# A change to a kernel

A Trainium2 kernel in raw Bass. Each change is traced through the code before it is run; then its result is given, and at the end why.

## The inputs

From the reference program:

~~~python
kernel_name = 'mk_macaron_d1_jaxref_r4_be4fd2'
~~~

The reference program's inputs, by name, type and shape:

~~~text
L0_attn_x: float32 [2, 4096, 256]
L0_attn_Wq: float32 [256, 256]
L0_attn_Wk: float32 [256, 256]
L0_attn_Wv: float32 [256, 256]
L0_attn_Wb: float32 [256, 4]
L0_attn_conv_q_w: float32 [256, 1, 4]
L0_attn_conv_k_w: float32 [256, 1, 4]
L0_attn_conv_v_w: float32 [256, 1, 4]
L0_attn_rms_w: float32 [64]
L0_attn_Wo: float32 [256, 256]
L0_ffn_gate_w: float32 [256, 8]
L0_ffn_w1: float32 [8, 256, 128]
L0_ffn_w2: float32 [8, 128, 256]
L0_ffn_w3: float32 [8, 256, 128]
~~~

## The kernel

This version passes the check below. Parts that the changes do not touch are left out, as marked.

~~~python
from contextlib import ExitStack
import concourse.bass as bass
from concourse import mybir
ACT = mybir.ActivationFunctionType
ALU = mybir.AluOpType
AX = mybir.AxisListType
F32 = mybir.dt.float32
F32R = mybir.dt.float32r
F16 = mybir.dt.float16
I32 = mybir.dt.int32
B, L, D = 2, 4096, 256
EPS = 1e-5
ROW = 264
NSB = 8
NHB = 2 * NSB
GROUPS = [[[0], [1], [2, 3], [4, 5], [6, 7]],
          [[0, 1], [2, 3], [4, 5], [6], [7]]]
NTM, TM = 16, 39
COST = {
    "z": 0.165, "ab": 0.107, "y": 0.43, "htr": 0.107, "gpm": 0.18, "kqs": 0.32, "tr": 0.1, "sm": 0.11, "pt": 0.07, "otr": 0.16,
    "vtr": 0.165, "wo": 0.58, "tok": 0.055, "lgm": 0.055, "rk": 0.05, "am": 0.035, "m21": 0.055, "ktr": 0.11, "prepp": 0.2,
    "nb": 0.07, "ab2": 0.16, "act": 0.52, "bt": 0.16, "gd": 0.16, "hi": 0.31, "hth": 0.26, "kt": 0.26, "mb": 0.16, "mba": 0.26, "o2": 0.52,
    "oev": 0.48, "oth": 0.48, "prepa": 0.78, "sa": 0.25, "sl": 0.2, "sqs": 0.52, "ssa": 0.26, "t0": 0.57, "yc": 0.48, "xna": 0.49,
    "cv": 0.66, "h": 0.26, "htl": 0.33, "lan": 0.3, "lge": 0.16, "ln": 0.25, "lo": 0.33, "mbv": 0.33, "ms": 0.34, "on": 0.6, "otl": 0.6,
    "pm": 0.33, "prep": 0.4, "r": 0.17, "r2": 0.33, "res": 0.66, "scal": 0.09, "ssv": 0.33, "sv": 0.26, "vt": 0.6,
    "halo": 0.2, "kap": 2.9, "lanz": 0.9, "lop": 0.62, "mbd": 0.7, "rs": 0.96, "rso": 1.6, "zero": 0.3, "const": 0.2,
}
class Sem:
    def __init__(self, handle, name):
        self.handle, self.name, self.count, self.owner, self.times = handle, name, 0, None, {0: 0.0}
    def now(self):
        return (self, self.count)
class Queue:
    moving = 0.0
    def __init__(self, name, cost, late):
        self.late = late
        self.name, self.cost, self.ops, self.reached, self.clock = name, cost, [], {}, 0.0
    def wait(self, *tokens):
        for sem, val in tokens:
            self.clock = max(self.clock, sem.times[val])
            if self.reached.get(sem, 0) < val:
                self.reached[sem] = val
                self.ops.append((None, sem, val))
    def op(self, fn, sem, cost=None, inc=1):
        if inc == 1:
            assert sem.owner in (None, self.name)
            sem.owner = self.name
        self.clock += COST.get(sem.name, self.cost) if cost is None else cost
        sem.count += inc
        sem.times[sem.count] = self.clock + self.late
        self.ops.append((fn, sem, inc))
        return (sem, sem.count)
    def dma(self, fn, sem, hold=0.73, cost=None, lead=0.65, tail=0.95):
        tok = self.op(fn, sem, cost, 16)
        Queue.moving = max(Queue.moving, self.clock + lead) + hold
        sem.times[sem.count] = Queue.moving + tail
        return tok
    def turn(self, fn, sem, hold, cost):
        return self.dma(fn, sem, hold, cost, 0.15)
    def run(self, eng):
        for fn, sem, val in self.ops:
            if fn is None:
                eng.wait_ge(sem.handle, val)
            else:
                ins = fn(eng)
                if sem is not None:
                    ins.then_inc(sem.handle, val)
class Banks:
    def __init__(self):
        self.free, self.kept = [], {}
    def give(self, bank, *read):
        for key, (b, tokens) in self.kept.items():
            if b is bank:
                tokens[key] = read
                del self.kept[key]
                return
        self.free.append((bank, read))
    def keep(self, bank, key, tokens):
        for i, (b, read) in enumerate(self.free):
            if b is bank:
                del self.free[i]
                tokens[key] = read
                return
        self.kept[key] = (bank, tokens)
class Work:
    def __init__(self, tokens, banks):
        self.tokens, self.banks, self.live = tokens, banks, []
    def go(self, strand, slack=0.0):
        self.live.append([strand, slack, next(strand)])
    def found(self, deps):
# ... lines 91 to 105 left out
    def run(self):
        while self.live:
# ... lines 108 to 120 left out
            if best is None:
                raise RuntimeError(f"no step can go on: {[(s[0].__name__, [d for d in s[2][1] if d and isinstance(d[0], str) and d not in self.tokens]) for s in self.live]}")
            _, s, toks = best
            eng = s[2][0]
            eng.wait(*toks)
            try:
                s[2] = s[0].send(self.banks.free.pop(0)[0] if len(s[2]) > 2 else None)
            except StopIteration:
                self.live.remove(s)
class Region:
    def __init__(self, tensor, size):
        self.t, self.size, self.off = tensor, size, 0
    def take(self, shape, dt=F32):
        n = 1
        for s in shape[1:]:
            n *= s
        words = (n * (2 if dt == F16 else 4) + 3) // 4
        words = (words + 7) // 8 * 8
        a = self.t[:, self.off:self.off + words]
        self.off += words
        assert self.off <= self.size, (self.off, self.size)
        if dt != F32:
            a = a.bitcast(dt)
        a = a[:, 0:n]
        if len(shape) > 2:
            names = " ".join(f"a{i}" for i in range(len(shape) - 1))
            a = a.rearrange(f"p ({names}) -> p {names}", **{f"a{i}": s for i, s in enumerate(shape[1:])})
        return a
def halves(group):
    return [h for s in group for h in (2 * s, 2 * s + 1)]
def group_of(ph, h):
    for g, grp in enumerate(GROUPS[ph]):
        if h // 2 in grp:
            return g, halves(grp).index(h)
def macaron(nc, x, Wq, Wk, Wv, Wb, cqw, ckw, cvw, rms_w, Wo, gate_w, w1, w2, w3, out):
    ctx = ExitStack()
    sems = {}
    def S(name):
        if name not in sems:
            sems[name] = Sem(ctx.enter_context(nc.semaphore(name)), name)
        return sems[name]
    dram = lambda name, shape, dt=F32: nc.dram_tensor(name, shape, dt, kind="Internal").ap()
    PE, AC, VE, PO, SP = (
        Queue(n, c, late) for n, c, late in (("pe", 0.1, 0.2), ("act", 0.3, 0.15), ("dve", 0.3, 0.13), ("pool", 1.04, 0.15), ("sp", 0.48, 0)))
    flat2 = lambda a: a.rearrange("p a b -> p (a b)")
    flat3 = lambda a: a.rearrange("p a b c -> p (a b c)")
    x1d, x2d = dram("x1d", [B, L, D]), dram("x2d", [B, L, D])
    XS = [dram(f"xs{i}", [TM * 128, ROW]) for i in range(4)]
    YD = [dram(f"yd{i}", [TM * 128, D]) for i in range(5)]
    w13d = [dram(f"w13d{i}", [128, 4096], F16) for i in range(2)]
    def region(name, words):
        return Region(ctx.enter_context(nc.sbuf_tensor(name, [128, words], F32)), words)
    ZC, ZR, ZX, ZY = region("zc", 6288), region("zr", 7480), region("zx", 23840), region("zy", 15520)
    bank_t = [ctx.enter_context(nc.psum_tensor(f"bk{i}", [128, 512], F32)) for i in range(4)]
    ZB = ctx.enter_context(nc.psum_tensor("zb", [128, 2, 512], F32))
    KQB = ctx.enter_context(nc.psum_tensor("kqb", [128, 512], F32))
    SBK = ctx.enter_context(nc.psum_tensor("sbk", [128, 512], F32))
    banks = Banks()
    kqb_b, sbk_b, zb_b = KQB[:, :], SBK[:, :], [ZB[:, b, :] for b in range(2)]
    for b in [t[:, :] for t in bank_t] + [kqb_b, sbk_b] + zb_b:
        banks.give(b)
    T = {}
    work = Work(T, banks)
    go = work.go
    BANK = True
    ident = ZC.take([128, 128])
    tri16 = ZC.take([128, 128], F16)
    ones16 = ZC.take([128, 128], F16)
    trilp = ZC.take([128, 64])
    bmask = ZC.take([128, 2, 32])
    hsel = ZC.take([128, 2])
    half = ZC.take([128, 2])
    iT = ZC.take([128, 40])
    rev8 = ZC.take([128, 8])
    tri9 = ZC.take([128, 9, 8])
    WA = [ZC.take([128, 2, 3, 256], F16) for _ in range(2)]
    WO = ZC.take([128, 2, 256])
    BW = [ZC.take([128, 2, 4], F16) for _ in range(2)]
    GW = [ZC.take([128, 2, 8], F16) for _ in range(2)]
    cw = ZC.take([128, 3, 2, 4])
    amax, scl, usc = (ZC.take([128, 8]) for _ in range(3))
    am8, ubh = (ZC.take([128, 1]) for _ in range(2))
    amd = ZC.take([128, 8])
    slot = [ZC.take([128, 2, NTM], I32) for _ in range(10)]
    tab = [ZC.take([128, 40], I32) for _ in range(10)]
    ett = [ZC.take([128, 40]) for _ in range(10)]
    xg = [ZC.take([128, 4, 256]) for _ in range(2)]
    zrow = ZC.take([128, ROW])
    rows = ZR.take([128, NTM, ROW])
    rows16 = rows.bitcast(F16)
    xT = [ZR.take([128, 4, 128], F16) for _ in range(4)]
    lg = [ZR.take([128, NTM, 8]) for _ in range(2)]
    RT = {n: ZR.take([128, NTM, 8]) for n in ("d", "oh1", "oh2", "x", "sl", "w")}
    RM = {n: ZR.take([128, NTM]) for n in ("m1", "r", "m2", "sum", "rc")}
    slotf = ZR.take([128, 2, NTM])
    mask = ZR.take([128, NTM + 1, 8], F16)
    cnt_i = ZR.take([128, 8], I32)
    tl8 = ZR.take([128, 8])
    ts9 = ZR.take([128, 9])
    ts9p = ZR.take([128, 9, 8])
    cmp7 = ZR.take([128, TM, 7])
    def norm_buffers(Z):
        return {"st": [Z.take([128, 6]) for _ in range(4)], "mv": [Z.take([128, 4, 2]) for _ in range(2)],
                "ve": [Z.take([128, 4]) for _ in range(2)], "rs": [Z.take([128, 4]) for _ in range(2)],
                "nb": [Z.take([128, 4]) for _ in range(2)], "xn": [Z.take([128, 256]) for _ in range(2)]}
    NB = {"r": norm_buffers(ZR)}
    def expert_buffers(Z):
        eb = {}
        eb["W13"] = [Z.take([128, 2, 8, 256], F16) for _ in range(2)]
        eb["W2"] = Z.take([128, 8, 256])
        eb["xe"] = [Z.take([128, 4, 256], F16) for _ in range(4)]
        eb["sr"] = [Z.take([128, TM, 8]) for _ in range(2)]
        eb["oneh"] = Z.take([128, TM, 8])
# ... lines 234 to 237 left out
        eb["ys"] = [Z.take([128, 4, 256]) for _ in range(2)]
        return eb
    EB = [expert_buffers(ZY)]
    ZY.off = 0
    EB.append(expert_buffers(ZX))
    zx_experts = ZX.off
    ZX.off = 0
    wst = ZX.take([128, 2, 8, 256])
    ast = ZX.take([128, 2, 4, 256])
    gst = ZX.take([128, 2, 8])
    bst = ZX.take([128, 2, 4])
    cwr = ZX.take([128, 3, 2, 4])
    rmc = ZX.take([128, 1])
    iota_i = ZX.take([128, 128], I32)
    iota_f = ZX.take([128, 128])
    onesrow = ZX.take([128, 128])
    ZX.off = 0
    KQ, Vt, PM, epr = ([None] * 4 for _ in range(4))
    def half_block(Z, i):
        KQ[i] = Z.take([128, 2, 2, 4, 2, 64])
        Vt[i] = Z.take([128, 2, 2, 256])
        PM[i] = Z.take([128, 4, 4, 64])
        epr[i] = Z.take([128, 4, 4])
    for i in (0, 1):
        half_block(ZX, i)
    NB["a"] = norm_buffers(ZX)
    xrow = [ZX.take([128, 512], F16) for _ in range(4)]
    xnT = [ZX.take([128, 4, 2, 272], F16) for _ in range(2)]
    tz = [ZX.take([128, 2, 256]) for _ in range(2)]
    sq = [ZX.take([128, 2, 256]) for _ in range(3)]
    Vc = [ZX.take([128, 2, 256]) for _ in range(2)]
    bet, kap, gam = (ZX.take([128, 4, 4]) for _ in range(3))
    ssk = ZX.take([128, 4, 4])
    gp = ZX.take([128, 8, 2, 2])
    gl = ZX.take([128, 32])
    Gd = ZX.take([128, 32, 32])
    Ll = ZX.take([128, 32, 32])
    Ml = ZX.take([128, 32, 32])
    tl = ZX.take([128, 256])
    assert ZX.off >= zx_experts
    Go = [ZX.take([128, 8, 4, 32]) for _ in range(2)]
    off = ZX.off
    Mx = ZX.take([128, 32, 32])
    MT = ZX.take([128, 32, 32])
    AB = ZX.take([128, 4, 32])
    MB = [ZX.take([128, 4, 64]) for _ in range(2)]
    xq = [ZX.t[:, off + 1024 * i:off + 1024 * i + 1024].rearrange("p (n d) -> p n d", n=4) for i in range(2)]
    for i in (2, 3):
        half_block(ZY, i)
    SS = ZY.take([128, 4, 128])
    Rb = [ZY.take([128, 4, 64]) for _ in range(2)]
    mB = ZY.take([128, 4, 128])
    KT = [ZY.take([128, 4, 64]) for _ in range(2)]
    Ot = [ZY.take([128, 2, 256]) for _ in range(2)]
    o2 = ZY.take([128, 2, 256])
    ms = ZY.take([128, 8])
    mse, rso = ([ZY.take([128, 8]) for _ in range(2)] for _ in range(2))
    oT = [ZY.take([128, 4, 128]) for _ in range(2)]
    xres = [ZY.take([128, 2, 256]) for _ in range(4)]
    def const(fn):
        PO.wait(S("const").now())
        return PO.op(fn, S("const"))
    const(lambda e: e.memset(zrow, 0.0))
    T["zrow",] = const(lambda e: e.memset(half[:, 1:2], -0.5))
    const(lambda e: e.memset(half[:, 0:1], 0.5))
    const(lambda e: e.iota(iota_i, [[1, 128]], base=0, channel_multiplier=-1))
    const(lambda e: e.tensor_copy(iota_f, iota_i))
    const(lambda e: e.tensor_scalar(ident, iota_f, 0.0, None, op0=ALU.is_equal))
    T["ident",] = const(lambda e: e.memset(onesrow, 1.0))
    def constants():
        yield PO, [("ident",)]
        const(lambda e: e.tensor_scalar(tri16, iota_f, 0.0, None, op0=ALU.is_gt))
        const(lambda e: e.memset(ones16, 1.0))
        for q in range(2):
            const(lambda e, q=q: e.tensor_scalar(
                trilp[64 * q:64 * q + 64, :], iota_f[64 * q:64 * q + 64, 64 * q:64 * q + 64], 0.0, None, op0=ALU.is_ge))
        const(lambda e: e.iota(iota_i[:, 0:40], [[1, 40]], base=0, channel_multiplier=0))
        const(lambda e: e.tensor_copy(iT, iota_i[:, 0:40]))
        t = const(lambda e: e.tensor_scalar(rev8, iT[:, 0:8], -1.0, 8.0, op0=ALU.mult, op1=ALU.add))
        VE.wait(t)
        T["tri9",] = VE.op(lambda e: e.tensor_tensor(
# ... lines 319 to 323 left out
        for q in range(2):
            T["const",] = const(lambda e, q=q: e.memset(hsel[64 * q:64 * q + 64, q:q + 1], 1.0))
        PO.wait(T["const",])
    def table():
        yield AC, [("zrow",)]
        T["table",] = AC.op(lambda e: e.activation(ubh, half[:, 1:2], ACT.Silu), S("table"))
    def loads():
# ... lines 331 to 353 left out
        for i in (2, 3):
            yield SP, [("o", 8 * i)]
            yield from zero_rows(i, 0, 39)
    def zero_rows(i, t0, t1):
        yield SP, [("zrow",)]
        T["zero", i, t0] = SP.dma(lambda e: e.dma_start(
            XS[i].rearrange("(t p) c -> p t c", p=128)[:, t0:t1, :], zrow.unsqueeze(1).to_broadcast([128, t1 - t0, ROW])), S(f"zero{i}{t0}"), 0.37 * (t1 - t0))
    def vprep(fn, *w):
        VE.wait(S("prep").now(), *w)
        return VE.op(fn, S("prep"))
    def aprep(fn, *w):
        AC.wait(*w)
        return AC.op(fn, S("prepa"))
    def scales(c0, c1):
        n = c1 - c0
        bk = yield PE, [S("prep").now(), ("ident",)], BANK
# ... lines 370 to 382 left out
        vprep(lambda e: e.tensor_scalar(ui, ai, float(10 << 23), None, op0=ALU.subtract))
    def split16(hi, lo, src, col, *w):
        yield AC, [S("prep").now(), *w]
        th = aprep(lambda e: e.activation(hi, src, ACT.Copy, scale=scl[:, col:col + 1]))
        yield VE, [th]
        T["split", col] = vprep(lambda e: e.scalar_tensor_tensor(lo, src, scl[:, col:col + 1], hi, op0=ALU.mult, op1=ALU.subtract))
# ... lines 389 to 401 left out
        for kk in range(2):
# ... lines 403 to 422 left out
    def save():
        eb = EB[0]
        yield SP, [("w13", 0), ("y", 40)]
        for i in range(2):
            T["wsave",] = SP.dma(lambda e, i=i: e.dma_start(w13d[i], flat3(eb["W13"][i])), S("wsave"), 2.9)
    NORM = {"r0": (VE, AC, VE), "r1": (AC, AC, PO), "a": (AC, AC, PO)}
    def norm(tag, n, src, toks, finish):
        nb = NB[tag]
        mv, ve, rs = (nb[k][n % 2] for k in ("mv", "ve", "rs"))
        yield VE, list(toks) + ([T["agg", tag]] if ("agg", tag) in T else [])
        for li in range(4):
            t = VE.op(lambda e, li=li: e.bn_stats(nb["st"][li], src[li]), S("ln"), 0.33)
        yield VE, [t] + ([("nf", tag, n - 2)] if n > 1 else [])
        for li in range(4):
            t = T["agg", tag] = VE.op(lambda e, li=li: e.bn_aggr(mv[:, li, :], nb["st"][li]), S("ln"), 0.1)
        yield VE, [t]
        t = VE.op(lambda e: e.tensor_scalar(ve, mv[:, :, 1], EPS, None, op0=ALU.add), S("ln"), 0.07)
        yield PO, [t, ("zrow",)]
        T["rs", tag, n] = PO.op(lambda e: e.tensor_tensor(rs, ve, half[:, 1:2].to_broadcast([128, 4]), op=ALU.pow), S("rs"))
        yield VE, [("rs", tag, n)]
        T["nb", tag, n] = VE.op(lambda e: e.scalar_tensor_tensor(nb["nb"][n % 2], mv[:, :, 0], -1.0, rs, op0=ALU.mult, op1=ALU.mult), S("nb"))
        for li in range(4):
            go(finish(li))
    def norm_rows(tag, n, li, src, hi, lo, free):
        nb = NB[tag]
        mv, rs = (nb[k][n % 2] for k in ("mv", "rs"))
        i = 4 * n + li
        xn = nb["xn"][i % 2]
        by_x, by_hi, by_lo = NORM[tag if tag == "a" else f"r{n // NHB}"]
        yield by_x, [("rs", tag, n), ("nb", tag, n)] + ([("row", tag, i - 2)] if i > 1 else [])
        if by_x is VE:
            tn = VE.op(lambda e: e.tensor_scalar(xn, src, mv[:, li, 0:1], rs[:, li:li + 1], op0=ALU.subtract, op1=ALU.mult), S("ln"), 0.32)
        else:
            tn = AC.op(lambda e: e.activation(xn, src, ACT.Identity, scale=rs[:, li:li + 1], bias=nb["nb"][n % 2][:, li:li + 1]), S("xna"))
        T.setdefault(("nf_", tag, n), []).append(tn)
        if len(T["nf_", tag, n]) == 4:
            T["nf", tag, n] = tuple(T["nf_", tag, n])
        yield by_hi, [tn] + free
        if by_hi is AC:
            th = AC.op(lambda e: e.activation(hi, xn, ACT.Copy), S("hi"))
        else:
            th = VE.op(lambda e: e.tensor_copy(hi, xn), S("hiv"), 0.2)
        yield by_lo, [th, tn] + free
        if by_lo is VE:
            to = VE.op(lambda e: e.tensor_tensor(lo, xn, hi, op=ALU.subtract), S("lo"))
        else:
            to = PO.op(lambda e: e.tensor_tensor(lo, xn, hi, op=ALU.subtract), S("lop"))
        T["row", tag, i] = (th, to)
    def xq_loads():
        for h in range(NHB):
            yield SP, [("nf", "r", h - 2)] if h > 1 else []
            for b in range(2):
                T["xq", h] = SP.dma(lambda e, h=h, b=b: e.dma_start(
                    xq[h % 2][:, b::2, :], x[b, 256 * h:256 * h + 256, :].rearrange("(j p) d -> p j d", p=128)), S(f"xq{h % 2}"))
    def route_front(ph, h, src, toks):
        n = NHB * ph + h
        g, q = group_of(ph, h)
        gn = 5 * ph + g
        def finish(li):
            i = 4 * (n % 4) + li
            z = (4 * n + li) % 4
            yield from norm_rows("r", n, li, src[li], rows16[:, i, 0:256], rows16[:, i, 256:512], [("scat", n - 4)] if n > 3 else [])
            yield SP, list(T["row", "r", 4 * n + li]) + ([("xT", n - 1)] if n else [])
            T["xTl", n, li] = SP.turn(lambda e: e.dma_start_transpose(xT[z], rows16[:, i, 0:512]), S(f"xT{z}"), 0.45, 1.18)
        yield from norm("r", n, src, toks, finish)
        go(route_logits(n, g, q, gn))
    def route_logits(n, g, q, gn):
        bk = yield PE, [("gate",)] + [("xTl", n, li) for li in range(4)], BANK
        for li in range(4):
            for j, (a, w) in enumerate(((0, 0), (2, 0), (0, 1))):
                for kk in range(2):
                    t = PE.op(lambda e, a=a, w=w, kk=kk, li=li, j=j: e.matmul(
                        bk[:, 8 * li:8 * li + 8], xT[li][:, a + kk, :], GW[w][:, kk, :],
                        start=(j == 0 and kk == 0), stop=(j == 2 and kk == 1)), S("lgm"))
        T["xT", n] = t
        yield VE, [t] + ([("lgf", gn - 2)] if gn > 1 else [])
        T["lg", n] = VE.op(lambda e: e.tensor_scalar(flat2(lg[gn % 2][:, 4 * q:4 * q + 4, :]), bk[:, 0:32], usc[:, 0:1], None, op0=ALU.mult), S("lge"))
        banks.give(bk, T["lg", n])
    def route_fronts():
        for h in range(NHB):
            yield from route_front(0, h, [xq[h % 2][:, li, :] for li in range(4)], [("xq", h)])
        for h in range(NHB):
            yield from route_front(1, h, [xres[(2 * h + li // 2) % 4][:, li % 2, :] for li in range(4)], [("x2", 2 * h), ("x2", 2 * h + 1)])
    def route_tops():
        for ph in range(2):
            for g, grp in enumerate(GROUPS[ph]):
                hs = halves(grp)
                nt = 4 * len(hs)
                n0 = NHB * ph + hs[0]
                r0 = 4 * (n0 % 4)
                NS = 2 * nt + 7
                gi = 5 * ph + g
                yield from route_top(ph, g, gi, nt, n0, r0, NS)
    def route_top(ph, g, gi, nt, n0, r0, NS):
        LG = lg[gi % 2][:, 0:nt, :]
        R = {k: a[:, 0:nt, :] for k, a in RT.items()}
        M = {k: a[:, 0:nt] for k, a in RM.items()}
# ... lines 520 to 528 left out
        tx = v(lambda e: e.tensor_scalar(R["x"], R["x"], 1.0, None, op0=ALU.subtract))
        def silu():
            yield AC, [tx]
            T["sl", gi] = AC.op(lambda e: e.activation(R["sl"], R["x"], ACT.Silu), S("sl"))
# ... lines 533 to 556 left out
        bk = yield PE, [t, ("const",)], BANK
# ... lines 558 to 606 left out
    def scatters():
        for ph in range(2):
            for g, grp in enumerate(GROUPS[ph]):
                gi = 5 * ph + g
                hs = halves(grp)
                NS = 8 * len(hs) + 7
# ... lines 613 to 630 left out
    for ph in range(2):
        for g, grp in enumerate(GROUPS[ph]):
            NS = 16 * len(grp) + 7
# ... lines 634 to 674 left out
    def expert_up(ph):
        eb = EB[ph]
        r0, ld = 8, 0
        for u, (p_, g, t, n, NS) in enumerate(pairs):
# ... lines 679 to 684 left out
                def ld(e, t=t, r0=r0, gi=gi, NS=NS):
                    if not regs:
                        regs.extend(e.alloc_register(f"expert{j}") for j in range(16))
                    m = min(8, NS - t)
                    return e.load(regs[r0:r0 + m], tab[gi][0:1, t:t + m])
# ... lines 690 to 692 left out
            for m in range(n):
                for j, (a, w) in enumerate(((0, 0), (2, 0), (0, 1))):
                    for kk in range(2):
                        def mm(e, m=m, j=j, a=a, w=w, kk=kk, u=u, bk=bk, r=r0 + t % 8 + m):
                            if j == 0 and kk == 0:
                                vals[u][m] = e.snap(regs[r], min_val=0, max_val=7 * 256)
                            wv = eb["W13"][w][:, kk, :, :].rearrange("p e h -> p (e h)")[:, bass.ds(vals[u][m], 256)]
                            return e.matmul(bk[:, 256 * m:256 * m + 256], eb["xe"][u % 4][:, a + kk, 128 * m:128 * m + 128], wv,
                                            start=(j == 0 and kk == 0), stop=(j == 2 and kk == 1))
# ... lines 702 to 705 left out
        _, g, t, n, NS = pairs[u]
# ... lines 707 to 719 left out
    def expert_turn(ph):
        eb = EB[ph]
        for u, (p_, g, t, n, NS) in enumerate(pairs):
            if p_ != ph:
                continue
            bk = yield PE, [("h", u), ("ident",)] + ([("y", u - 2)] if u > 1 else []), BANK
            for m in range(n):
                tt = PE.op(lambda e, m=m, u=u, bk=bk: e.transpose(bk[:, 128 * m:128 * m + 128], eb["hh"][u % 2][:, m, :], ident), S("htr"))
            T["tr", u] = tt
            go(expert_parts(ph, u, n, bk, tt))
    def expert_parts(ph, u, n, bk, tt):
        hT = flat2(EB[ph]["hT"][u % 2])[:, 0:128 * n]
        yield AC, [tt] + ([("y", u - 2)] if u > 1 else [])
        T["hT", u] = AC.op(lambda e: e.activation(hT, bk[:, 0:128 * n], ACT.Copy), S("hth"))
        banks.give(bk, T["hT", u])
# ... lines 735 to 741 left out
                def mm(e, m=m, u=u, bk=bk):
                    wv = eb["W2"].rearrange("p e h -> p (e h)")[:, bass.ds(vals[u][m], 256)]
                    return e.matmul(bk[:, 256 * m:256 * m + 256], eb["hT"][u % 2][:, m, :], wv, start=True, stop=True)
# ... lines 745 to 747 left out
    def expert_out(ph, u, bk, ty):
        _, g, t, n, NS = pairs[u]
# ... lines 750 to 752 left out
        yield AC, [ty] + ([("ysf", k - 2)] if k > 1 else [])
        ty = AC.op(lambda e: e.activation(flat2(ys)[:, 256 * m0:256 * (m0 + n)], bk[:, 0:256 * n], ACT.Copy, scale=0.5), S("yc"))
        banks.give(bk, ty)
        if m0 + n == 4 or t + n == NS:
            t0 = t - m0
            yield SP, [ty] + ([("g", 0, h) for h in halves(GROUPS[0][g])] if ph else [])
            T["ysf", k] = SP.dma(lambda e: e.dma_start(
                YD[g][128 * t0:128 * (t + n), :].rearrange("(n q) d -> q n d", q=128), ys[:, 0:m0 + n, :]), S(f"ys{k % 2}"), 1.46)
            if t + n == NS:
                T["yd", ph, g] = (T["ysf", k], T["ysf", k - 1])
                if u == half_pairs - 1:
                    T["zy",] = tuple(S(n).now() for n in ("ab", "sa", "h", "htr", "hth", "y", "yc", "sv")) + T["yd", ph, g] + (T["wsave",],)
    def gathers(ph, source, sink):
        for h in range(NHB):
            n = NHB * ph + h
            k = n % 2
            g, q = group_of(ph, h)
# ... lines 770 to 772 left out
            if n > 1:
                free = [("xgs", n - 2)] + ([("nf", "a", n - 2)] if n - 2 < NHB else [])
            yield SP, free + ([("x2s", 2 * h), ("x2s", 2 * h + 1)] if ph else [("yd", ph, g)])
            for b in range(2):
# ... lines 777 to 779 left out
            for c in range(2):
                for li in range(4):
                    yield PO, [tx, ("slot", ph, g), ("yd", ph, g), t.get(li)]
                    t[li] = PO.dma(lambda e, li=li, c=c, k=k, gi=gi, q=q, yd=yd: e.indirect_dma_start(
                        xg[k][:, li, :], None, yd, bass.IndirectOffsetOnAxis(ap=slot[gi][:, c, 4 * q + li:4 * q + li + 1], axis=0),
                        compute_op=ALU.add), S(f"g{c}{k}{li}"), 0.37)
                    if c:
                        T["gt", n, li] = t[li]
            T["g", ph, h] = tuple(t.values())
            go(gather_store(n, k, h, sink, tuple(t.values())))
    def gather_store(n, k, h, sink, toks):
        yield SP, toks
        for b in range(2):
            t = SP.dma(lambda e, b=b: e.dma_start(
                sink[b, 256 * h:256 * h + 256, :].rearrange("(j p) d -> p j d", p=128), xg[k][:, b::2, :]), S(f"xs{k}"))
        T["xgs", n] = t
    def slot_free(h):
        return [("zy",)] if h in (2, 3) else []
    def attention_start():
        yield PO, [("wa",), ("const",)]
        T["zx",] = T["wa",]
        for p in range(2):
            T["xnT0",] = PO.op(lambda e, p=p: e.memset(xnT[p][:, :, :, 0:16], 0.0), S("zero"))
        for i, b in enumerate(zb_b):
            banks.keep(b, ("zb", i), T)
    def norms():
        for h in range(NHB):
            p = h % 2
            order = [(b, j) for b in range(2) for j in range(2)]
            def finish(i, h=h, p=p):
                b, j = order[i]
                yield from norm_rows("a", h, i, src[i], xrow[i][:, 0:256], xrow[i][:, 256:512], [("xnTl", h - 1, i)] if h else [])
                yield SP, (list(T["row", "a", 4 * h + i]) + ([("proj", h - 2)] if h > 1 else [])
                           + [("halo", h - 1) if h else ("xnT0",)])
                T["xnTl", h, i] = SP.turn(lambda e: e.dma_start_transpose(
                    xnT[p][:, :, b, 16 + 128 * j:144 + 128 * j], xrow[i]), S(f"xnT{4 * p + i}"), 0.45, 1.18)
            src = [xg[p][:, 2 * j + b, :] for b, j in order]
            yield from norm("a", h, src, [("gt", h, 2 * j + b) for b, j in order] + ([("zx",)] if h == 0 else []), finish)
            if h:
                yield PO, [("xnTl", h - 1, i) for i in range(4)] + ([("proj", h - 2)] if h > 1 else []) + [("xnT0",)]
                T["halo", h] = PO.op(lambda e, p=p: e.tensor_copy(xnT[p][:, :, :, 13:16], xnT[1 - p][:, :, :, 269:272]), S("halo"))
            else:
                T["halo", h] = T["xnT0",]
    def projections():
        n = 0
        for h in range(NHB):
            p = h % 2
            for w, hp in ((0, 0), (0, 1), (1, 0), (1, 1), (2, 0), (2, 1)):
                yield PE, ([("xnTl", h, i) for i in range(4)] + [("halo", h), ("wa",), ("zb", 0), ("zb", 1)]
                           + ([("cv", n - 1)] if n else []))
                for b in range(2):
                    for j, (a, ww) in enumerate(((0, 0), (2, 0), (0, 1))):
                        for kk in range(2):
                            t = PE.op(lambda e, b=b, j=j, a=a, ww=ww, kk=kk, w=w, hp=hp, p=p: e.matmul(
                                ZB[:, b, 0:259], WA[ww][:, kk, w, 128 * hp:128 * hp + 128], xnT[p][:, a + kk, b, 13:272],
                                start=(j == 0 and kk == 0), stop=(j == 2 and kk == 1)), S("z"))
                go(convolve(h, w, hp, n, t))
                n += 1
            go(squares(h, t))
            T["projz", h] = t
    def convolve(h, w, hp, n, t):
        s4 = h % 4
        tb = tz[n % 2]
        yield AC, [t, ("wa",)] + ([("silu", n - 2)] if n > 1 else [("zx",)])
        t = AC.op(lambda e: e.activation(tb, ZB[:, :, 0:256], ACT.Copy, scale=cw[:, w, hp, 0:1]), S("t0"))
        for q in range(1, 4):
            yield VE, [t]
            t = VE.op(lambda e, q=q: e.scalar_tensor_tensor(tb, ZB[:, :, q:q + 256], cw[:, w, hp, q:q + 1], tb, op0=ALU.mult, op1=ALU.add), S("cv"))
        T["cv", n] = t
        if w < 2:
            dst = KQ[s4][:, hp, :, :, w, :]
            i = (2 * w + hp) % 3
            yield AC, [t] + ([("chunk", 4 * (h - 4) + 3)] if h > 3 else slot_free(h))
            t = T["silu", n] = T["kq", h, w, hp] = AC.op(lambda e: e.activation(dst, tb.rearrange("p b (c s) -> p b c s", c=4), ACT.Silu), S("act"))
            before = (h - 1, 2 * w + hp + 3) if 2 * w + hp < 2 and h else (h, 2 * w + hp - 3)
            before = {0: ("ssq", h - 1, 1), 1: ("ssq", h - 1, 0), 2: ("ssq", h - 1, 1), 3: ("ssq", h, 0)}[2 * w + hp]
            yield AC, [t] + ([before] if before[1] >= 0 else [])
            T["sq", h, w, hp] = AC.op(lambda e: e.activation(sq[i].rearrange("p b (c s) -> p b c s", c=4), dst, ACT.Square), S("sqs"))
        else:
            yield AC, [t] + ([("vtr", h - 1)] if h else [])
            T["silu", n] = T["vc", h, hp] = AC.op(lambda e: e.activation(Vc[hp], tb, ACT.Silu), S("act"))
    def squares(h, tz_):
        p, s4 = h % 2, h % 4
        def sums(w, bk):
            for i in range(4):
                b, j = divmod(i, 2)
                for hp in range(2):
                    t = PE.op(lambda e, i=i, b=b, j=j, hp=hp: e.matmul(
                        bk[:, 4 * i + 2 * hp:4 * i + 2 * hp + 2], sq[(2 * w + hp) % 3][:, b, 128 * j:128 * j + 128], hsel, start=True, stop=True), S("tok"))
            return t
        v = lambda fn: VE.op(fn, S("scal"))
        bk = yield PE, [("sq", h, 0, 0), ("sq", h, 0, 1), ("const",)], BANK
        t = T["ssq", h, 0] = sums(0, bk)
        yield VE, [t] + ([("kap", h - 1), ("gam", h - 1)] if h else [])
        t = T["ssk", h] = v(lambda e: e.tensor_copy(ssk, bk[:, 0:16].rearrange("p (i c) -> p i c", c=4)))
        banks.give(bk, t)
        def kappa():
            yield PO, [t] + ([("vt", h - 1)] if h else [])
            T["kap", h] = PO.op(lambda e: e.tensor_tensor(kap, ssk, half[:, 0:1].unsqueeze(1).to_broadcast([128, 4, 4]), op=ALU.pow), S("kap"))
        go(kappa())
        bk2 = yield PE, [("sq", h, 1, 0), ("sq", h, 1, 1)], BANK
        sums(1, bk2)
        for i in range(4):
            b, j = divmod(i, 2)
            for n, (a, ww) in enumerate(((0, 0), (2, 0), (0, 1))):
                for kk in range(2):
                    t2 = PE.op(lambda e, i=i, b=b, j=j, n=n, a=a, ww=ww, kk=kk: e.matmul(
                        bk2[:, 32 + 4 * i:36 + 4 * i], xnT[p][:, a + kk, b, 16 + 128 * j:144 + 128 * j], BW[ww][:, kk, :],
                        start=(n == 0 and kk == 0), stop=(n == 2 and kk == 1)), S("tok"))
        T["ssq", h, 1] = t2
        T["proj", h] = (t2, tz_)
        yield AC, [t2] + ([("gam", h - 1)] if h else [])
        tb = AC.op(lambda e: e.activation(bet, bk2[:, 32:48].rearrange("p (i h) -> p i h", h=4), ACT.Tanh, scale=ubh[:, 0:1]), S("bt"))
        yield VE, [tb] + ([("epf", h - 4)] if h > 3 else slot_free(h))
        T["ep", h] = v(lambda e: e.tensor_scalar(epr[s4], bk2[:, 0:16].rearrange("p (i c) -> p i c", c=4), 64.0 * EPS, None, op0=ALU.mult))
        banks.give(bk2, T["ep", h])
        yield VE, [t] + ([("gam", h - 1)] if h else [])
        t3 = v(lambda e: e.reciprocal(gam, ssk))
        t4 = v(lambda e: e.tensor_scalar(bet, bet, 0.5, 0.5, op0=ALU.mult, op1=ALU.add))
        yield VE, [t3, t4]
        t5 = v(lambda e: e.tensor_tensor(gam, gam, bet, op=ALU.mult))
        yield VE, [t5] + ([("gl", h // 2 - 1)] if h > 1 else [])
        for pp in range(2):
            for q in range(2):
                c0 = 4 * (h % 2) + pp
                t6 = v(lambda e, pp=pp, q=q, c0=c0: e.tensor_copy(
                    gp[64 * q:64 * q + 64, c0:c0 + 3:2, :, :].rearrange("p j b x -> p b j x"),
                    gam[64 * pp:64 * pp + 64, :, q::2].rearrange("p (b j) x -> p b j x", b=2)))
        T["gpk", h] = T["gam", h] = t6
    def products():
        for h in range(NHB):
            s4 = h % 4
            for cc in range(4):
                bk = yield PE, [("kq", h, w, hp) for w in range(2) for hp in range(2)] + products_free(h), BANK
                for u in range(4):
                    b, hp = divmod(u, 2)
                    for q in range(2):
                        r = slice(64 * q, 64 * q + 64)
                        t = PE.op(lambda e, b=b, hp=hp, u=u, r=r, cc=cc, bk=bk, s4=s4: e.matmul(
                            bk[r, 128 * u:128 * u + 128], KQ[s4][r, hp, b, cc, 0, :], flat2(KQ[s4][r, hp, b, cc, :, :]),
                            start=True, stop=True), S("gpm"))
                go(products_out(h, cc, bk, t))
            for b in range(2):
                bk = yield PE, [("vc", h, 0), ("vc", h, 1), ("ident",), ("kap", h)] + ([("r", 4 * (h - 4) + 3)] if h > 3 else slot_free(h)), BANK
                for j in range(2):
                    for hp in range(2):
                        t = PE.op(lambda e, b=b, j=j, hp=hp, bk=bk: e.transpose(
                            bk[:, 256 * j + 128 * hp:256 * j + 128 * hp + 128], Vc[hp][:, b, 128 * j:128 * j + 128], ident), S("vtr"))
                if b:
                    T["vtr", h] = t
                go(values(h, b, bk, t))
    def products_free(h):
        k = h // 2
        return (([("chunk", 4 * (h - 4) + 3)] if h > 3 else slot_free(h)) + ([("gdf", k - 1)] if k else []) + ([("gof", k - 2)] if k > 1 else []))
    def products_out(h, cc, bk, t):
        s4 = h % 4
# ... lines 936 to 950 left out
    def values(h, b, bk, t):
        s4 = h % 4
        yield VE, [t, ("kap", h)] + ([("r", 4 * (h - 4) + 3)] if h > 3 else slot_free(h))
        t = VE.op(lambda e: e.tensor_tensor(
            Vt[s4][:, b, :, :].rearrange("p j (h i) -> p (j h) i", i=64), bk.rearrange("p (x i) -> p x i", i=64),
            kap[:, 2 * b:2 * b + 2, :].rearrange("p j h -> p (j h)").unsqueeze(2).to_broadcast([128, 8, 64]), op=ALU.mult), S("vt"))
        banks.give(bk, t)
        T["vtb", h, b] = t
        if ("vtb", h, 1 - b) in T:
            T["vt", h] = (t, T["vtb", h, 1 - b])
# ... lines 961 to 992 left out
            tmd = T["mbd", G] = PO.op(lambda e, mb=mb, c=c: e.tensor_tensor(
                mb.rearrange("p u (x i) -> p u x i", x=2), MT[:, 4 * c:4 * c + 4, :].unsqueeze(2).to_broadcast([128, 4, 2, 32]),
                bmask.unsqueeze(1).to_broadcast([128, 4, 2, 32]), op=ALU.mult), S("mbd"))
# ... lines 996 to 1032 left out
    def state_start():
        yield PO, [("zy",)]
        PO.op(lambda e: e.memset(SS, 0.0), S("zero"))
        T["ss",] = PO.op(lambda e: e.memset(mB, 0.0), S("zero"))
        banks.keep(kqb_b, ("kqb",), T)
        banks.keep(sbk_b, ("sbk",), T)
# ... lines 1039 to 1087 left out
    def state_copy(G, ts, tq):
        yield AC, [ts, tq]
        for q in range(2):
            r = slice(64 * q, 64 * q + 64)
            T["ssa", G] = AC.op(lambda e, r=r: e.activation(SS[r, :, r], sv_[r], ACT.Copy), S("ssa"))
    def residuals():
        for t in range(4 * NSB):
            z = t % 4
            yield SP, [("xgs", t // 2)] + ([("x2s", t - 4), ("nf", "r", NHB + t // 2 - 2)] if t > 3 else [("zy",)])
            T["xres", t] = SP.dma(lambda e, z=z, t=t: e.dma_start(xres[z], x1d[:, 128 * t:128 * t + 128, :].rearrange("b p d -> p b d")), S(f"xres{z}"))
    def outputs():
        for t in range(4 * NSB):
# ... lines 1100 to 1105 left out
            yield VE, [tt] + ([T["mse", t - 1]] if t else [])
            tm = T["ms", t] = VE.op(lambda e: e.tensor_reduce(ms, o2.rearrange("p b (h i) -> p (b h) i", i=64), AX.X, ALU.add), S("ms"), 0.6)
            yield VE, [tm, ("ep", h)] + ([T["rso", t - 2]] if t > 1 else [])
            tm = T["mse", t] = VE.op(lambda e, oi=oi, s4=s4, j=j: e.scalar_tensor_tensor(
                mse[oi].rearrange("p (b h) -> p b h", b=2), ms.rearrange("p (b h) -> p b h", b=2), 1.0 / 64,
                epr[s4][:, j::2, :], op0=ALU.mult, op1=ALU.add), S("ms"), 0.1)
            if j:
                T["epf", h] = tm
            yield PO, [tm] + ([T["on", t - 2]] if t > 1 else [])
            tr = T["rso", t] = PO.op(lambda e, oi=oi: e.tensor_tensor(rso[oi], mse[oi], half[:, 1:2].to_broadcast([128, 8]), op=ALU.pow), S("rso"))
            yield VE, [tr, tt]
            to = T["on", t] = VE.op(lambda e, ov=ov, oi=oi: e.tensor_tensor(ov, ov, rso[oi].unsqueeze(2).to_broadcast([128, 8, 64]), op=ALU.mult), S("on"))
            bk = yield PE, [to], BANK
            for u in range(4):
                b, hp = divmod(u, 2)
                tt = PE.op(lambda e, u=u, b=b, hp=hp, bk=bk, oi=oi: e.transpose(bk[:, 128 * u:128 * u + 128], Ot[oi][:, b, 128 * hp:128 * hp + 128], ident), S("otr"))
            T["otf", t] = tt
            bv = bk.rearrange("p (u x) -> p u x", u=4)
            yield AC, [tt] + ([T["wo", t - 2]] if t > 1 else [])
            th = AC.op(lambda e, bv=bv, oi=oi: e.activation(oT[oi], bv, ACT.Copy), S("oth"))
            banks.give(bk, th)
            bk = yield PE, [th], BANK
            for b in range(2):
                for hp in range(2):
                    tw = PE.op(lambda e, b=b, hp=hp, bk=bk, oi=oi: e.matmul(
                        bk[:, 256 * b:256 * b + 256], oT[oi][:, 2 * b + hp, :], WO[:, hp, :], start=(hp == 0), stop=(hp == 1)), S("wo"))
            T["wo", t] = tw
            go(add_residual(t, z, bk, tw))
    def add_residual(t, z, bk, tw):
        xv = flat2(xres[z])
        yield VE, [tw, ("xres", t)]
        T["x2", t] = VE.op(lambda e: e.tensor_tensor(xv, bk, xv, op=ALU.add), S("res"))
        banks.give(bk, T["x2", t])
        yield SP, [T["x2", t]]
        T["x2s", t] = SP.dma(lambda e: e.dma_start(x2d[:, 128 * t:128 * t + 128, :].rearrange("b p d -> p b d"), xres[z]), S(f"xst{z}"))
    def attention_end():
        last = 6 * NHB - 1
        yield SP, [("cv", last), ("vt", NHB - 1), ("mt", NSB - 1), ("chunk", 4 * (NHB - 2) - 1), ("r", 4 * (NHB - 2) - 1), ("epf", NHB - 3),
                   ("proj", NHB - 1), ("kap", NHB - 1), ("silu", last), ("wsave",), ("ep", NHB - 1), ("gam", NHB - 1), ("zy",)]
        eb = EB[1]
        for i in range(2):
            SP.dma(lambda e, i=i: e.dma_start(flat3(eb["W13"][i]), w13d[i]), S("wload"), 2.9)
        t = SP.dma(lambda e: e.dma_start(eb["W2"], w2.rearrange("e p d -> p e d")), S("wload"), 2.9)
        T["wload",] = T["w13", 1] = T["w2", 1] = t
        for b in zb_b:
            banks.give(b, T["cv", last])
        G = 8 * NSB - 1
        yield PE, [("o", G), ("ssa", G)]
        banks.give(kqb_b, T["o", G])
        banks.give(sbk_b, T["ssa", G])
    for strand, slack in (
            (table(), 0), (loads(), 0), (xq_loads(), 0), (weights(), 0), (constants(), 0),
            (route_fronts(), 0), (route_tops(), 0), (scatters(), 0),
            (expert_loads(0), 0), (expert_up(0), 0), (expert_turn(0), 0), (expert_down(0), 0),
            (gathers(0, x, x1d), 0), (attention_start(), 0), (norms(), 0), (projections(), 0), (products(), 0), (lanes(), 0),
            (state_start(), 0), (merges(), 0), (keys(), 0), (states(), 0), (residuals(), 0), (outputs(), 0), (attention_end(), 0),
            (expert_loads(1), 0), (expert_up(1), 0), (expert_turn(1), 0), (expert_down(1), 0), (gathers(1, x2d, out), 0)):
        go(strand, slack)
    work.run()
    SP.wait(*[S(f"xst{i}").now() for i in range(4)], *[S(f"xs{i}").now() for i in range(2)])
    with nc.Block() as block:
        @block.sync
        def _(e):
            SP.run(e)
        @block.gpsimd
        def _(e):
            PO.run(e)
        @block.scalar
        def _(e):
            AC.run(e)
        @block.vector
        def _(e):
            VE.run(e)
        @block.tensor
        def _(e):
            PE.run(e)
    ctx.close()
_INS = ['L0_attn_x', 'L0_attn_Wq', 'L0_attn_Wk', 'L0_attn_Wv', 'L0_attn_Wb', 'L0_attn_conv_q_w', 'L0_attn_conv_k_w', 'L0_attn_conv_v_w', 'L0_attn_rms_w', 'L0_attn_Wo', 'L0_ffn_gate_w', 'L0_ffn_w1', 'L0_ffn_w2', 'L0_ffn_w3']
_OUTS = [((2, 4096, 256), 'float32')]
def kernel(**inputs):
    import numpy as _np
    import concourse.bacc as _bacc
    from concourse import mybir as _mybir
    from concourse.bass_utils import run_bass_kernel_spmd as _run
    nc = _bacc.Bacc("TRN2", target_bir_lowering=False, num_devices=1)
    arrays, args = {}, []
    for name in _INS:
# ... lines 1193 to 1196 left out
        args.append(nc.dram_tensor(f"in_{name}_dram", a.shape, _mybir.dt.from_np(a.dtype), kind="ExternalInput").ap())
    for i, (shape, dtype) in enumerate(_OUTS):
        dt = _mybir.dt.from_np(_np.dtype(dtype))
        args.append(nc.dram_tensor(f"out_{i}_dram", shape, dt, kind="ExternalOutput").ap())
    macaron(nc, *args)
    r = _run(nc, [arrays], core_ids=[0])
    got = tuple(r.results[0][f"out_{i}_dram"] for i in range(len(_OUTS)))
    return got[0]
~~~

## The check

Each version is built for the chip and then run in the instruction-level simulator with its race detector on. The run must end, and the outputs must be finite and agree with the reference within bounds. A version can fail by a data race, a semaphore race, a deadlock, NaN or inf, wrong values, a read of memory that it has not written, or a refusal by the build. The simulator fills memory that was never written with NaN and refuses most reads of bytes that still belong to an earlier tile. The race detector takes semaphore waits and drains, with what follows from them, as order. Queue order serves between TensorE's matmuls and transposes, except in the row-tile case below; on another engine it does not order a compute instruction's write after an earlier compute instruction's read, whatever the distance. It also counts as data races, when nothing orders them, two engines on one PSUM bank and 32-partition quadrant, reads included; two matmuls from different row tiles of one tiling mode into one bank and quadrant; and two Pool instructions in which different Q7 cores both read or both write the same 16 partitions, the cores being counted from each operand's start partition. A wait on an engine's compute instruction covers its earlier compute instructions. Most reads of SBUF or PSUM bytes last written under another tensor's name are refused, padding included.

## Change 1, to the kernel above

~~~diff
--- before.py
+++ after.py
@@ -17,13 +17,13 @@
           [[0, 1], [2, 3], [4, 5], [6], [7]]]
 NTM, TM = 16, 39
 COST = {
-    "z": 0.165, "ab": 0.107, "y": 0.43, "htr": 0.107, "gpm": 0.18, "kqs": 0.32, "tr": 0.1, "sm": 0.11, "pt": 0.07, "otr": 0.16,
+    "z": 0.28, "ab": 0.107, "y": 0.43, "htr": 0.107, "gpm": 0.18, "kqs": 0.32, "tr": 0.1, "sm": 0.11, "pt": 0.07, "otr": 0.16,
     "vtr": 0.165, "wo": 0.58, "tok": 0.055, "lgm": 0.055, "rk": 0.05, "am": 0.035, "m21": 0.055, "ktr": 0.11, "prepp": 0.2,
     "nb": 0.07, "ab2": 0.16, "act": 0.52, "bt": 0.16, "gd": 0.16, "hi": 0.31, "hth": 0.26, "kt": 0.26, "mb": 0.16, "mba": 0.26, "o2": 0.52,
     "oev": 0.48, "oth": 0.48, "prepa": 0.78, "sa": 0.25, "sl": 0.2, "sqs": 0.52, "ssa": 0.26, "t0": 0.57, "yc": 0.48, "xna": 0.49,
     "cv": 0.66, "h": 0.26, "htl": 0.33, "lan": 0.3, "lge": 0.16, "ln": 0.25, "lo": 0.33, "mbv": 0.33, "ms": 0.34, "on": 0.6, "otl": 0.6,
     "pm": 0.33, "prep": 0.4, "r": 0.17, "r2": 0.33, "res": 0.66, "scal": 0.09, "ssv": 0.33, "sv": 0.26, "vt": 0.6,
-    "halo": 0.2, "kap": 2.9, "lanz": 0.9, "lop": 0.62, "mbd": 0.7, "rs": 0.96, "rso": 1.6, "zero": 0.3, "const": 0.2,
+    "hal": 0.2, "zh": 0.11, "kap": 2.9, "lanz": 0.9, "lop": 0.62, "mbd": 0.7, "rs": 0.96, "rso": 1.6, "zero": 0.3, "const": 0.2,
 }
 class Sem:
     def __init__(self, handle, name):
@@ -170,14 +170,13 @@
     w13d = [dram(f"w13d{i}", [128, 4096], F16) for i in range(2)]
     def region(name, words):
         return Region(ctx.enter_context(nc.sbuf_tensor(name, [128, words], F32)), words)
-    ZC, ZR, ZX, ZY = region("zc", 6288), region("zr", 7480), region("zx", 23840), region("zy", 15520)
-    bank_t = [ctx.enter_context(nc.psum_tensor(f"bk{i}", [128, 512], F32)) for i in range(4)]
-    ZB = ctx.enter_context(nc.psum_tensor("zb", [128, 2, 512], F32))
+    ZC, ZR, ZX, ZY = region("zc", 6288), region("zr", 7480), region("zx", 23920), region("zy", 15520)
+    bank_t = [ctx.enter_context(nc.psum_tensor(f"bk{i}", [128, 512], F32)) for i in range(6)]
     KQB = ctx.enter_context(nc.psum_tensor("kqb", [128, 512], F32))
     SBK = ctx.enter_context(nc.psum_tensor("sbk", [128, 512], F32))
     banks = Banks()
-    kqb_b, sbk_b, zb_b = KQB[:, :], SBK[:, :], [ZB[:, b, :] for b in range(2)]
-    for b in [t[:, :] for t in bank_t] + [kqb_b, sbk_b] + zb_b:
+    kqb_b, sbk_b = KQB[:, :], SBK[:, :]
+    for b in [t[:, :] for t in bank_t] + [kqb_b, sbk_b]:
         banks.give(b)
     T = {}
     work = Work(T, banks)
@@ -261,8 +260,9 @@
     for i in (0, 1):
         half_block(ZX, i)
     NB["a"] = norm_buffers(ZX)
-    xrow = [ZX.take([128, 512], F16) for _ in range(4)]
-    xnT = [ZX.take([128, 4, 2, 272], F16) for _ in range(2)]
+    xrow = [ZX.take([128, 4, 2, 128], F16) for _ in range(2)]
+    xnT = [ZX.take([128, 2, 4, 256], F16) for _ in range(2)]
+    zh, zt, hb = ([ZX.take([128, 6, 2, 3]) for _ in range(2)] for _ in range(3))
     tz = [ZX.take([128, 2, 256]) for _ in range(2)]
     sq = [ZX.take([128, 2, 256]) for _ in range(3)]
     Vc = [ZX.take([128, 2, 256]) for _ in range(2)]
@@ -798,54 +798,67 @@
     def attention_start():
         yield PO, [("wa",), ("const",)]
         T["zx",] = T["wa",]
-        for p in range(2):
-            T["xnT0",] = PO.op(lambda e, p=p: e.memset(xnT[p][:, :, :, 0:16], 0.0), S("zero"))
-        for i, b in enumerate(zb_b):
-            banks.keep(b, ("zb", i), T)
+        T["hb", 0] = PO.op(lambda e: e.memset(hb[0], 0.0), S("zero"))
     def norms():
         for h in range(NHB):
             p = h % 2
             order = [(b, j) for b in range(2) for j in range(2)]
             def finish(i, h=h, p=p):
                 b, j = order[i]
-                yield from norm_rows("a", h, i, src[i], xrow[i][:, 0:256], xrow[i][:, 256:512], [("xnTl", h - 1, i)] if h else [])
-                yield SP, (list(T["row", "a", 4 * h + i]) + ([("proj", h - 2)] if h > 1 else [])
-                           + [("halo", h - 1) if h else ("xnT0",)])
-                T["xnTl", h, i] = SP.turn(lambda e: e.dma_start_transpose(
-                    xnT[p][:, :, b, 16 + 128 * j:144 + 128 * j], xrow[i]), S(f"xnT{4 * p + i}"), 0.45, 1.18)
+                yield from norm_rows("a", h, i, src[i], xrow[b][:, 0:2, j, :], xrow[b][:, 2:4, j, :], [("xnTl", h - 1, b)] if h else [])
+                if ("row", "a", 4 * h + (i ^ 1)) not in T:
+                    return
+                yield SP, list(T["row", "a", 4 * h + i] + T["row", "a", 4 * h + (i ^ 1)]) + ([("proj", h - 2)] if h > 1 else [("zx",)])
+                T["xnTl", h, b] = SP.turn(lambda e: e.dma_start_transpose(
+                    xnT[p][:, b, :, :].rearrange("p a (j s) -> p (a j) s", j=2), flat3(xrow[b])), S(f"xnT{2 * p + b}"), 0.9, 1.25)
             src = [xg[p][:, 2 * j + b, :] for b, j in order]
             yield from norm("a", h, src, [("gt", h, 2 * j + b) for b, j in order] + ([("zx",)] if h == 0 else []), finish)
-            if h:
-                yield PO, [("xnTl", h - 1, i) for i in range(4)] + ([("proj", h - 2)] if h > 1 else []) + [("xnT0",)]
-                T["halo", h] = PO.op(lambda e, p=p: e.tensor_copy(xnT[p][:, :, :, 13:16], xnT[1 - p][:, :, :, 269:272]), S("halo"))
-            else:
-                T["halo", h] = T["xnT0",]
     def projections():
-        n = 0
         for h in range(NHB):
             p = h % 2
             for w, hp in ((0, 0), (0, 1), (1, 0), (1, 1), (2, 0), (2, 1)):
-                yield PE, ([("xnTl", h, i) for i in range(4)] + [("halo", h), ("wa",), ("zb", 0), ("zb", 1)]
-                           + ([("cv", n - 1)] if n else []))
-                for b in range(2):
-                    for j, (a, ww) in enumerate(((0, 0), (2, 0), (0, 1))):
-                        for kk in range(2):
-                            t = PE.op(lambda e, b=b, j=j, a=a, ww=ww, kk=kk, w=w, hp=hp, p=p: e.matmul(
-                                ZB[:, b, 0:259], WA[ww][:, kk, w, 128 * hp:128 * hp + 128], xnT[p][:, a + kk, b, 13:272],
-                                start=(j == 0 and kk == 0), stop=(j == 2 and kk == 1)), S("z"))
-                go(convolve(h, w, hp, n, t))
-                n += 1
+                n = 6 * h + 2 * w + hp
+                bk = yield PE, [("xnTl", h, b) for b in range(2)] + [("hb", h), ("wa",)] + ([("silu", n - 2)] if n > 1 else [("zx",)]), BANK
+                for j, (a, ww) in enumerate(((0, 0), (2, 0), (0, 1))):
+                    for kk in range(2):
+                        t = PE.op(lambda e, j=j, a=a, ww=ww, kk=kk, w=w, hp=hp, p=p, bk=bk: e.matmul(
+                            bk, WA[ww][:, kk, w, 128 * hp:128 * hp + 128], xnT[p][:, :, a + kk, :],
+                            start=(j == 0 and kk == 0), stop=(j == 2 and kk == 1)), S("z"))
+                go(convolve(h, w, hp, n, bk, t))
             go(squares(h, t))
-            T["projz", h] = t
-    def convolve(h, w, hp, n, t):
+            if h + 1 < NHB:
+                go(halo(h))
+    def halo(h):
+        z, zt_, o = zh[h % 2], zt[h % 2], hb[(h + 1) % 2]
+        cq = lambda q, m: cw[:, :, :, q].rearrange("p w k -> p (w k)").unsqueeze(2).unsqueeze(3).to_broadcast([128, 6, 2, m])
+        m = lambda fn: PO.op(fn, S("hal"))
+        yield PO, [("zh", h)] + ([("hbf", h - 1)] if h else [])
+        t = m(lambda e: e.tensor_tensor(o, z, cq(0, 3), op=ALU.mult))
+        for q in (1, 2):
+            yield PO, [t]
+            t = m(lambda e, q=q: e.tensor_tensor(zt_[:, :, :, 0:3 - q], z[:, :, :, q:3], cq(q, 3 - q), op=ALU.mult))
+            yield PO, [t]
+            t = m(lambda e, q=q: e.tensor_tensor(o[:, :, :, 0:3 - q], o[:, :, :, 0:3 - q], zt_[:, :, :, 0:3 - q], op=ALU.add))
+        T["hb", h + 1] = t
+    def convolve(h, w, hp, n, bk, t):
         s4 = h % 4
+        n6 = 2 * w + hp
         tb = tz[n % 2]
-        yield AC, [t, ("wa",)] + ([("silu", n - 2)] if n > 1 else [("zx",)])
-        t = AC.op(lambda e: e.activation(tb, ZB[:, :, 0:256], ACT.Copy, scale=cw[:, w, hp, 0:1]), S("t0"))
+        z = bk.rearrange("p (b s) -> p b s", b=2)
+        yield AC, [t, ("wa",), ("hb", h)] + ([("silu", n - 2)] if n > 1 else [("zx",)]) + ([("hb", h - 1)] if h > 1 else [])
+        if h + 1 < NHB:
+            T["zh", h] = AC.op(lambda e: e.activation(zh[h % 2][:, n6, :, :], z[:, :, 253:256], ACT.Copy), S("zh"))
+        th = AC.op(lambda e: e.activation(tb[:, :, 0:3], hb[h % 2][:, n6, :, :], ACT.Copy), S("t0"), 0.11)
+        if n6 == 5:
+            T["hbf", h] = th
+        th = AC.op(lambda e: e.activation(tb[:, :, 3:256], z[:, :, 0:253], ACT.Copy, scale=cw[:, w, hp, 0:1]), S("t0"))
+        t = th
         for q in range(1, 4):
             yield VE, [t]
-            t = VE.op(lambda e, q=q: e.scalar_tensor_tensor(tb, ZB[:, :, q:q + 256], cw[:, w, hp, q:q + 1], tb, op0=ALU.mult, op1=ALU.add), S("cv"))
+            t = VE.op(lambda e, q=q: e.scalar_tensor_tensor(
+                tb[:, :, 3 - q:256], z[:, :, 0:253 + q], cw[:, w, hp, q:q + 1], tb[:, :, 3 - q:256], op0=ALU.mult, op1=ALU.add), S("cv"))
         T["cv", n] = t
+        banks.give(bk, t)
         if w < 2:
             dst = KQ[s4][:, hp, :, :, w, :]
             i = (2 * w + hp) % 3
@@ -884,7 +897,7 @@
             for n, (a, ww) in enumerate(((0, 0), (2, 0), (0, 1))):
                 for kk in range(2):
                     t2 = PE.op(lambda e, i=i, b=b, j=j, n=n, a=a, ww=ww, kk=kk: e.matmul(
-                        bk2[:, 32 + 4 * i:36 + 4 * i], xnT[p][:, a + kk, b, 16 + 128 * j:144 + 128 * j], BW[ww][:, kk, :],
+                        bk2[:, 32 + 4 * i:36 + 4 * i], xnT[p][:, b, a + kk, 128 * j:128 * j + 128], BW[ww][:, kk, :],
                         start=(n == 0 and kk == 0), stop=(n == 2 and kk == 1)), S("tok"))
         T["ssq", h, 1] = t2
         T["proj", h] = (t2, tz_)
@@ -1147,8 +1160,6 @@
             SP.dma(lambda e, i=i: e.dma_start(flat3(eb["W13"][i]), w13d[i]), S("wload"), 2.9)
         t = SP.dma(lambda e: e.dma_start(eb["W2"], w2.rearrange("e p d -> p e d")), S("wload"), 2.9)
         T["wload",] = T["w13", 1] = T["w2", 1] = t
-        for b in zb_b:
-            banks.give(b, T["cv", last])
         G = 8 * NSB - 1
         yield PE, [("o", G), ("ssa", G)]
         banks.give(kqb_b, T["o", G])
~~~

### Trace

1. Hunks in order.
 - `COST`: `"z"` becomes 0.28; `"halo"` is replaced by `"hal"` and `"zh"`.
 - Memory: `zx` grows from 23840 to 23920 words; `bank_t` goes from four banks to six; `ZB` is gone.
 - Buffers: `xrow` becomes two `[128, 4, 2, 128]` tiles, `xnT` becomes `[128, 2, 4, 256]`, and `zh`, `zt`, `hb` are new, two of each.
 - `attention_start`: one memset of `hb[0]` replaces the `xnT` margin memsets and the `zb` keeps.
 - `norms`: one transpose per batch half; the Pool halo copy is removed.
 - `projections`: 512-column matmuls into a pool bank, plus `go(halo(h))`.
 - `halo` is a new Pool chain on semaphore `hal`.
 - `convolve`: saves three tail columns in `zh`, takes the first three from `hb`, and gives the bank back.
 - `squares` is reindexed; `attention_end` loses the `zb` returns.

2. Space. SBUF is 6288 + 7480 + 23920 + 15520 = 53208 words, or 212832 bytes per partition. The Trainium skill's SBUF page gives 224 KiB less 16 KiB of scratch, about 208 KiB, so next to nothing remains. Inside `zx`, `xrow` stays at 1024 words, `xnT` goes from 2176 to 2048, and six new tiles of 36 words round to 40 each, 240. The net is +112 against 80 more in the region, so 32 words of earlier slack are needed. The experts' offset `zx_experts` cannot be formed because `expert_buffers` is partly left out, but it does not affect `half_block` and what follows, whose sum starts again at `ZX.off = 0`. Words: two half blocks 2·(2048+1024+1024+16) = 8224; norm buffers 4·8 + 2·(8+8+8+8+256) = 608; `xrow`, `xnT` and the new tiles 3312; `tz`, `sq`, `Vc` 7·512 = 3584; `bet` to `gl` 4·16+32+32 = 128; `Gd`, `Ll`, `Ml` 3072; `tl` 256; `Go` 2048; `Mx`, `MT` 2048; `AB` 128; `MB` 512. The total is 23920, exactly the region. PSUM is 6 + 1 + 1 = 8 banks.

3. Transpose layout. `flat3(xrow[b])` has 1024 columns indexed (a, j, s). The destination is `p (a j) s` with j = 2, so block 2a + j lands at `xnT[p][:, b, a, 128j:]`. `squares` reads `xnT[p][:, b, a + kk, 128 * j:...]`, which is the same place. Closed.

4. Does the paired transpose start with only one row ready? `if ("row", "a", 4 * h + (i ^ 1)) not in T: return` ends the earlier strand; the later one waits on both rows' tokens. i and i ^ 1 share b, as 0,1 give b = 0 and 2,3 give b = 1. Reuse of `xrow[b]` waits `("xnTl", h - 1, b)`, and reuse of `xnT[p]` waits `("proj", h - 2)`, which holds the last gate matmul and the last projection. For h = 0 and 1 the transpose waits `("zx",)`. Closed.

5. Operand shapes. `hi` is now `[128, 2, 128]` against `xn` of `[128, 256]`, and the matmul output `bk` is 512 flat columns against a moving operand of 2 × 256. Element counts agree, and 512 fp32 columns are exactly one bank. The Trainium skill does not say that ranks must match; the builder's check is unseen. Some doubt about the build remains.

6. PSUM bank life. AC reads `bk` for `zh` and for `t0`; VE waits on `th`, the last AC instruction, and then runs three `cv`. A wait on an engine's compute instruction covers its earlier compute instructions, so AC and VE do not meet on the bank. `banks.give(bk, t)` carries the last `cv`. The bank is pinned only until then, and `("silu", n - 2)` limits projections to about two banks. `kqb` and `sbk` are still kept and returned. Closed.

7. Seed columns. `tb[:, :, 0:3]` comes from `hb`, `tb[:, :, 3:256]` from column s - 3 times tap 0. Then q = 1 adds columns 0:254 to `tb[2:256]`, up to q = 3 over all 256. Halo tap q needs tail element s + q at position s, and `o[..., 0:3 - q] += z[..., q:3]·cw[q]` gives that. The tail `z[:, :, 253:256]` is right. Values agree, provided `zh` is complete.

8. Reuse of the small buffers. Halo h writes `hb[(h + 1) % 2]`, last read by convolutions of h - 1; it waits `("hbf", h - 1)`, set only for `n6 == 5`. `zh[h % 2]` is rewritten in convolutions of h after waiting `("hb", h - 1)`, which is the end of halo h - 2. `zt` is rewritten inside one halo only after `yield PO, [t]`; across two halos, the `zh` token follows AC's wait on `("hb", h)`. Closed.

9. Is `zh` complete when halo reads it? The write is `T["zh", h] = AC.op(lambda e: e.activation(zh[h % 2][:, n6, :, :], ...), S("zh"))`, run for every n6 from 0 to 5, so the key exists from n6 = 0 and is overwritten five times. The reader is `yield PO, [("zh", h)]`, followed by `e.tensor_tensor(o, z, cq(0, 3), op=ALU.mult)` over all six planes. Unlike `hbf`, the key has no `n6 == 5` guard.

10. Hand trip at h = 0. Matmul n = 5 is issued once `("silu", 3)` exists. At that moment planes 0 to 3 of `zh` are recorded, with semaphore count 4, perhaps 5 if convolution 4 is issued. The generator then does `go(convolve(0, 2, 1, 5, bk, t))`, `go(squares)` and `go(halo(0))` without another yield. Halo 0's key is present at once with value 4 or 5, while the plane 5 write needs the matmuls just issued. By the cost table six of them take 6 × 0.28 = 1.68 plus 0.2, so convolution 5 starts almost 2 µs after PE starts, while Pool may go as soon as it is free.

11. Does anything else hold halo until plane 5? For h = 0 there is no other dependency. For h = 7, `("hbf", 6)` concerns the previous trip; at h = 14, `("hbf", 13)` likewise. `("hb", h)` orders AC after the previous halo, not this halo after plane 5. If the scheduler takes halo first, the emitted wait is `zh` ≥ 6h + 4 or 6h + 5, and the plane 5 activation is count 6h + 6. Pool's read and ACT's write of `zh[h % 2][:, 5]` then have no order between them. Only a busy Pool queue at every one of the fifteen trips would record the last token first. `found` and part of `run` are left out, so the choice is not seen; Pool also carries kap at 2.9 and `lop`, which can delay it.

12. Should the read run early at h = 0, plane 5 lies in `zx`, whose bytes may hold staged weights under the same tensor name; later trips see the plane of h - 2. Those values would be wrong, but where the plane was already written on an earlier trip the unordered pair is reported as a race first.

13. Remaining places: `cq` broadcasts three free dims on Pool over SBUF only, and w, k strides 8 and 4 merge. `attention_end` waits `("cv", last)`, whose AC part waited `("hb", 15)`, so the last halo precedes the reload. Closed.

14. Weighing: the only ordering fault printed is the `zh` token, possible at any of fifteen trips and likely at one at least. The rank mismatch of step 5 is a lesser risk. The forecast is a data race on `zh` between ACT and Pool.

Verdict before the run: it fails with a data race (chance of passing: 30 in 100).

### Result

The version failed with a data race.

~~~text
RaceCondition: Single-core race (core 0)
WRITE(zx) without proper synchronization with prior op READ(zx) which is Pool instruction #275, but this WRITE is only synchronized with Pool instructions through #274.
Prior Instruction I-2696 :  PL TensorTensor wait:S[t0]>=23 out=[dt.float32@zx_set+12104:[[23920, 128], [1, 36]]] in=[dt.float32@zx_set+11904:[[23920, 128], [1, 36]], dt.float32@zc_set+2600:[[6288, 128], [4, 6], [0, 2], [0, 3]]] op=AluOpType.mult  update:S[hal]++1
Current Instruction I-5962 : ACT Activation wait:S[act]>=16 out=[dt.float32@zx_set+11934:[[23920, 128], [1, 6]]] in=[dt.float32@bk2_set+253:[[512, 128], [256, 2], [1, 3]], 0, 1, 0] func=ActivationFunctionType.Copy  update:S[zh]++1
~~~

## Trying a fix

Step 9 found it. The trip is h = 2: Pool #275 reads all 36 words of `zh[0]` at 11904, `t0` ≥ 23 being `("hbf", 1)`; ACT writes plane 5 at 11934 after `act` ≥ 16. `halo` needs every plane's token; `hbf` likewise, as `silu` leaves neighbouring convolutions unordered.

~~~diff
--- before.py
+++ after.py
@@ -833,5 +833,5 @@
         cq = lambda q, m: cw[:, :, :, q].rearrange("p w k -> p (w k)").unsqueeze(2).unsqueeze(3).to_broadcast([128, 6, 2, m])
         m = lambda fn: PO.op(fn, S("hal"))
-        yield PO, [("zh", h)] + ([("hbf", h - 1)] if h else [])
+        yield PO, [("zh", h, i) for i in range(6)] + ([("hbf", h - 1, i) for i in range(6)] if h else [])
         t = m(lambda e: e.tensor_tensor(o, z, cq(0, 3), op=ALU.mult))
         for q in (1, 2):
@@ -848,8 +848,7 @@
         yield AC, [t, ("wa",), ("hb", h)] + ([("silu", n - 2)] if n > 1 else [("zx",)]) + ([("hb", h - 1)] if h > 1 else [])
         if h + 1 < NHB:
-            T["zh", h] = AC.op(lambda e: e.activation(zh[h % 2][:, n6, :, :], z[:, :, 253:256], ACT.Copy), S("zh"))
+            T["zh", h, n6] = AC.op(lambda e: e.activation(zh[h % 2][:, n6, :, :], z[:, :, 253:256], ACT.Copy), S("zh"))
         th = AC.op(lambda e: e.activation(tb[:, :, 0:3], hb[h % 2][:, n6, :, :], ACT.Copy), S("t0"), 0.11)
-        if n6 == 5:
-            T["hbf", h] = th
+        T["hbf", h, n6] = th
         th = AC.op(lambda e: e.activation(tb[:, :, 3:256], z[:, :, 0:253], ACT.Copy, scale=cw[:, w, hp, 0:1]), S("t0"))
         t = th
~~~

Six keys per trip hold `halo` back until every plane of `zh` is written and every reader of the old `hb` is recorded. Convolutions of trip h need only `hb` of h and h - 1, so the longer wait closes no cycle. Memory is unchanged. The build got past the new shapes; what remains is a later fault that the race hid, or an ordering in left-out lines that the shifted schedule exposes. Chance of passing: 80 in 100.

The patched version passed the check.

The pass bears out the `zh` token as the fault. Waiting for all six planes cures it, and gives up any start of `halo` before the last plane is stored. The claim "`hbf` likewise" is not right: the first two `zh` planes of trip h already wait `silu` of the two last convolutions of trip h - 1, so the extra `hbf` keys add no needed order. No run tested them alone, nor was the patched version run on a chip.

## Why change 1 failed

Rule, from the code: a token recorded on a compute instruction covers that instruction, its engine's earlier compute ones and what they had waited for, but not the engine's later ones. A key that several strands overwrite exists from the first write, and its reader takes whichever token stands when the reader is scheduled. Before the change the Pool halo copy waited on four separate keys, `("xnTl", h - 1, i)`, one for each transpose into the buffer it read.

A chip could be harmed: engines run unsynchronized, as the Trainium skill's architecture page states, and Pool may take an older trip's plane 5 into the convolution.

The trace in hindsight. Steps 9 to 11 decided it, and they hold. The run reported it at trip 2.

Step 12 has two false statements about what plane 5 holds. One is "whose bytes may hold staged weights": staging from `wst` to `onesrow` sums to 6584 words, which ends below `zh[0]`, so it never reaches there. The other is "later trips see the plane of h - 2", which fails for trip 1, the first to use `zh[1]`.

The counts that matter hold: 53208 words, 23920 in `zx`, 1.68 + 0.2, fifteen trips, and counts 6h + 4 to 6h + 6 where convolution 4 is recorded before convolution 5.

Step 8 trusts `hbf` at `n6 == 5` without asking whether convolution 4 comes first. Nothing orders those two directly, but the waits of the next trip's convolutions on `silu` close the gap.

Step 5's rank doubt is settled: the program built and ran. Steps 2 and 11 named what the left-out lines kept from view.

To carry over. When several strands overwrite one token key and a consumer reads what all of them write, check that the key is set only at the last write in issue order, with all the writes compute instructions of one engine, that the consumer waits on every part, or that its other waits cover the missing writes, since the key exists from the first write on.
